# A change to a kernel

A Trainium2 kernel in raw Bass. Each change is traced through the code before it is run; then its result is given, and at the end why.

## The inputs

From the reference program:

~~~python
kernel_name = 'mk_seq_preln_d2_jaxref_r8_0d22b3'
~~~

The reference program's inputs, by name, type and shape:

~~~text
L0_attn_x: float32 [8, 512, 128]
L0_attn_Wq: float32 [128, 128]
L0_attn_Wk: float32 [128, 128]
L0_attn_Wv: float32 [128, 128]
L0_attn_Wbeta: float32 [128, 16]
L0_attn_Wg: float32 [128, 128]
L0_attn_Wout: float32 [128, 128]
L0_attn_ln_g: float32 [128]
L0_attn_ln_b: float32 [128]
L0_ffn_rw1: float32 [128, 512]
L0_ffn_rb1: float32 [512]
L0_ffn_rw2: float32 [512, 8]
L0_ffn_rb2: float32 [8]
L0_ffn_ew1: float32 [8, 128, 512]
L0_ffn_eb1: float32 [8, 512]
L0_ffn_ew2: float32 [8, 512, 128]
L0_ffn_eb2: float32 [8, 128]
L1_attn_ln_w: float32 [128]
L1_attn_ln_b: float32 [128]
L1_attn_Wq: float32 [128, 64]
L1_attn_Wk: float32 [128, 64]
L1_attn_Wv: float32 [128, 128]
L1_attn_gk_w1: float32 [128, 16]
L1_attn_gk_w2: float32 [16, 64]
L1_attn_gk_b2: float32 [64]
L1_attn_Wg: float32 [128, 128]
L1_attn_rms_w: float32 [8]
L1_attn_Wo: float32 [128, 128]
L1_attn_W1: float32 [128, 256]
L1_attn_b1: float32 [256]
L1_attn_W2: float32 [256, 128]
L1_attn_b2: float32 [128]
L1_ffn_router_w: float32 [128, 16]
L1_ffn_router_b: float32 [16]
L1_ffn_w1: float32 [16, 128, 256]
L1_ffn_b1: float32 [16, 256]
L1_ffn_w2: float32 [16, 256, 128]
L1_ffn_b2: float32 [16, 128]
~~~

## The kernel

This version passes the check below. Parts that the changes do not touch are left out, as marked.

~~~python
import concourse.bass as bass
from concourse import mybir
from contextlib import ExitStack
class Steps:
    def __init__(self, eng, sem):
        self.eng, self.sem, self.count = eng, sem, 0
    def done(self, ins):
        ins.then_inc(self.sem, 1)
        self.count += 1
        self.eng.wait_ge(self.sem, self.count)
class LoopSteps:
    def __init__(self, eng, sem, base, per_round):
        self.eng, self.sem, self.base, self.per_round, self.value = eng, sem, base, per_round, 0
    def round(self, r, earlier=0):
        self.value = r * self.per_round + (self.base + earlier)
    def done(self, ins):
        ins.then_inc(self.sem, 1)
        self.value = self.value + 1
        self.eng.wait_ge(self.sem, self.value)
def build(nc, I, out):
    f32, f16, i32, u32 = mybir.dt.float32, mybir.dt.float16, mybir.dt.int32, mybir.dt.uint32
    ALU = mybir.AluOpType
    ACT = mybir.ActivationFunctionType
    AX = mybir.AxisListType.X
    MUL, ADD, SUB, MAX = ALU.mult, ALU.add, ALU.subtract, ALU.max
    B, T, C = I["L0_attn_x"].shape
    NT = T // 128
    TILES = B * NT
    H = 16
    D = C // H
    DK = 4
    E0, TOP0, CAP, HC0 = 8, 2, 512, 4
    ROWS = E0 * CAP
    E1, TOP1, HC1 = 16, 4, 2
    EPS = 1e-5
    GATE_NORM = 16.0
    SCALE = 1024.0
    bts = bass.ts
    ctx = ExitStack()
    with ctx:
        def sb(name, shape, dt=f32):
            return ctx.enter_context(nc.sbuf_tensor(name, shape, dt))
        def sem(name):
            return ctx.enter_context(nc.semaphore(name))
        resid = sb("resid", [128, TILES, C])
        A = [sb(f"A{n}", [128, B * T]) for n in range(1, 8)]
        A1, A2, A3, A4, A5, A6, A7 = A
        scratch = sb("scratch", [128, 11 * 1024])
        def carve(k, n=1):
            return scratch[:, k * 1024:(k + n) * 1024]
# ... lines 51 to 62 left out
        epsc = sb("epsc", [128, 1])
# ... lines 64 to 83 left out
        var = sb("var", [128, TILES])
        rstd = sb("rstd", [128, TILES])
# ... lines 86 to 88 left out
        PS = ctx.enter_context(nc.psum_tensor("PS", [128, 8, 512], f32))
        def bank(n, k=1):
            return PS[:, n, :] if k == 1 else PS[:, n:n + k, :]
        disp = nc.dram_tensor("disp", (ROWS, C), f32).ap()
        eo_rows = nc.dram_tensor("eo_rows", (ROWS, C), f32).ap()
        HEAD = 4
        def at(n, k=0):
            return n + (HEAD + 1 - k)
        SIGNALS = {
# ... lines 98 to 116 left out
        def S(name):
            return signals[name]
        def start_signals(eng, who):
            for n in SIGNALS[who]:
                eng.sem_inc(S(n), HEAD)
# ... lines 122 to 132 left out
        s_dve, s_links = sem("dve_steps"), sem("dve_loop_steps")
# ... lines 134 to 136 left out
        def stage_end(eng, k):
            eng.drain().then_inc(stage_done, 1)
            eng.wait_ge(stage_done, 4 * (k + 1))
        def wait_apart(eng):
            eng.sem_inc(s_carried, 1)
        def skewed(eng, body):
            for b in range(2):
                body(b, b % 2, b == 0, False, 0)
            with eng.Fori(1, B // 2 - 1) as i:
                for u in range(2):
                    body(2 * i + u, u, False, False, i)
            for b in range(B - 2, B):
                body(b, b % 2, False, b == B - 1, b // 2)
        q0, k0, v0, sg0, bk0 = A1, A2, A3, A4, A5
        q_hl = A6[:, :].bitcast(f16).rearrange("p (s n) -> p s n", s=2)
        bk_hl = A7[:, :].bitcast(f16).rearrange("p (s n) -> p s n", s=2)
        o0 = A1
        xn5 = A3[:, :].rearrange("p (n c) -> p n c", c=C)
        eb2_rep = A2[:, 0:E0 * C].rearrange("p (e c) -> p e c", c=C)
        xd = A5[:, :].rearrange("p (n c) -> p n c", c=C)
# ... lines 157 to 171 left out
        def pair(k):
            return carve(k).rearrange("p (j t) -> p j t", j=2)
# ... lines 174 to 179 left out
        def halves(k):
            return [carve(k)[:, u * 512:(u + 1) * 512] for u in range(2)]
# ... lines 182 to 206 left out
        def routing(col, n, dt=f32):
            return [small[:, 512 * u + col:512 * u + col + n].bitcast(dt) if dt != f32
                    else small[:, 512 * u + col:512 * u + col + n] for u in range(2)]
        def by_expert(v):
            return v.rearrange("p (n e) -> p n e", e=E0)
# ... lines 212 to 227 left out
        def _(sp):
            xv = I["L0_attn_x"].rearrange("b (n p) c -> b p n c", p=128)
            for b in range(B):
                sp.dma_start(resid[:, b * NT:(b + 1) * NT, :], xv[b]).then_inc(s_x, 16)
            count = 0
            def load(dst, src):
                nonlocal count
                sp.dma_start(dst, src).then_inc(s_w, 16)
                count += 1
            def row(v, n=128):
                return v.rearrange("(a n) -> a n", n=n)
# ... lines 239 to 292 left out
            for b in range(B):
                sp.wait_ge(S("m1_acc"), at((b + 1) * E1 - 1))
                sp.dma_start(ov[b], resid[:, b * NT:(b + 1) * NT, :]).then_inc(s_out, 16)
            sp.wait_ge(s_out, 16 * B)
        @block.gpsimd
# ... lines 298 to 351 left out
            def additions(pre, v, pairs):
                for b in range(B):
                    for p in range(pairs):
                        n = b * pairs + p
                        pool.wait_ge(S(pre + "coef"), at(n))
                        pool.wait_ge(S(pre + "scanned"), at(n, 2))
                        pool.tensor_tensor(cbuf[p % 2], cs[p % 2],
                                           v[:, bts(b, T)].unsqueeze(1).to_broadcast([128, 2, T]),
                                           MUL).then_inc(S(pre + "c"), 1)
# ... lines 361 to 407 left out
        def _(act):
            A_ = nc.scalar.activation
            def norm_std(n):
                act.wait_ge(s_var, n + 1)
                A_(rstd[:, :], var[:, :], ACT.Sqrt, bias=epsc[:, 0:1]).then_inc(s_std, 1)
            start_signals(act, "act")
            act.wait_ge(s_const, 1)
# ... lines 415 to 419 left out
            def xT_copy(b, u):
                act.wait_ge(S("tr1"), at(b))
                act.wait_ge(S("proj_v"), at(b, 2))
                A_(xT[u], bank(u), ACT.Copy).then_inc(S("xT1"), 1)
            def stage1(b, u, first, last, i):
                c = bts(b, T)
                if not last:
# ... lines 427 to 443 left out
            act.wait_ge(S("ss_k"), at(B - 1))
            A_(nrm[:, 0:512], bank(0), ACT.Sqrt).then_inc(s_nrm, 1)
            A_(nrm[:, 512:1024], bank(1), ACT.Sqrt).then_inc(s_nrm, 1)
            for b in range(B):
                c = bts(b, T)
# ... lines 449 to 453 left out
            def outputs(pre, dst, b, u, pairs):
                act.wait_ge(S(pre + "acc"), at(b * pairs + pairs - 1))
                A_(dst[:, bts(b, T)], bank(6 + u), ACT.Copy).then_inc(S(pre + "o"), 1)
            def decays(b, u, first):
                for p in range(D // 2):
                    n = b * (D // 2) + p
                    act.wait_ge(S("r0_bk"), at(n))
                    act.wait_ge(S("r0_c"), at(n, 2))
                    act.wait_ge(S("r0_kk"), at(n, 2))
                    A_(cs[p % 2], bank(2 * (p % 2), 2), ACT.Copy).then_inc(S("r0_coef"), 1)
                    act.wait_ge(S("r0_kk"), at(n))
                    act.wait_ge(S("r0_scanned"), at(n, 2))
                    A_(decay[p % 2], kk[p % 2], ACT.Identity, scale=-1.0, bias=1.0).then_inc(S("r0_decay"), 1)
                    if p == 1 and not first:
                        outputs("r0_", o0, b - 1, 1 - u, D // 2)
# ... lines 469 to 480 left out
            act.wait_ge(S("o_var"), at(B - 1))
            A_(nrm[0:B, 0:512], bank(2)[0:B, :], ACT.Sqrt, bias=epsc[0:B, 0:1]).then_inc(s_nrm, 1)
            norm_std(1)
            stage_end(act, 4)
            def xT5_copy(b, u):
                act.wait_ge(S("xn5"), at(b))
                wait_apart(act)
                A_(xn5[:, bts(b, NT), :], xn[u], ACT.Copy).then_inc(S("xn5_kept"), 1)
                act.wait_ge(S("tr5"), at(b))
                A_(xT[u], bank(u), ACT.Copy).then_inc(S("xT5"), 1)
            def stage5(b, u, first, last, i):
                act.wait_ge(S("lg5_mm"), at(b, 2))
                for h in range(HC0):
                    act.wait_ge(S("hid5_mm"), at(b * HC0 + h))
                    A_(hid[u][:, h, :], bank(2 + h), ACT.Relu,
                       bias=cols[:, RB1 + h:RB1 + h + 1]).then_inc(S("hid5"), 1)
                if not last:
                    xT5_copy(b + 1, 1 - u)
            xT5_copy(0, 0)
            skewed(act, stage5)
            stage_end(act, 5)
            act.wait_ge(s_diff, 1)
            A_(tmpb[:, :], tmpa[:, :], ACT.Exp).then_inc(s_exp, 1)
            def xdT_copy(e):
                act.wait_ge(S("trd"), at(e))
                A_(xdT[e % 2], bank(e % 2), ACT.Copy).then_inc(S("xdT"), 1)
            def hidden0(e):
                act.wait_ge(S("m0_out_mm"), at(e, 2))
                for h in range(HC0):
                    n = e * HC0 + h
                    act.wait_ge(S("m0_hid_mm"), at(n))
                    A_(hid[e % 2][:, h, :], bank(2 + h), ACT.Relu,
                       bias=cols[:, EB1 + n:EB1 + n + 1]).then_inc(S("m0_hid"), 1)
            xdT_copy(0)
            xdT_copy(1)
            for e in range(E0):
                hidden0(e)
                if e < E0 - 2:
                    xdT_copy(e + 2)
            stage_end(act, 6)
            def deviations(b):
                for k in range(2):
                    act.wait_ge(S("x_var"), at(2 * b + k))
                    wait_apart(act)
                    A_(rstd[:, bts(b, NT)], var[:, bts(b, NT)], ACT.Sqrt, bias=epsc[:, 0:1]).then_inc(S("x_std"), 1)
            def hT_copy(b, u):
                act.wait_ge(S("tr7"), at(b))
                A_(hT1[:, bts(b, T)], bank(u), ACT.Identity, scale=cols[:, LNW1:LNW1 + 1],
                   bias=cols[:, LNB1:LNB1 + 1]).then_inc(S("hT7"), 1)
            def stage7(b, u, first, last, i):
                half = slice(64 * u, 64 * u + 64)
                act.wait_ge(S("g1_mm"), at(b))
                act.wait_ge(S("gk_mm"), at(b, 1))
                A_(g1s, bank(4)[0:16, :], ACT.Copy).then_inc(S("g1"), 1)
                act.wait_ge(S("g_mm7"), at(b))
                act.wait_ge(S("sg_7"), at(b, 2))
                A_(sgm[u], bank(3), ACT.Sigmoid).then_inc(S("sgm7"), 1)
                act.wait_ge(S("gk_mm"), at(b))
                A_(gate[half, bts(i, T)], bank(5)[half, :], ACT.Identity,
                   bias=cols[half, GKB:GKB + 1]).then_inc(S("gk_copied"), 1)
                if not last:
                    deviations(b + 1)
                    hT_copy(b + 1, 1 - u)
            deviations(0)
            hT_copy(0, 0)
            skewed(act, stage7)
            stage_end(act, 7)
            st = Steps(act, s_act)
            st.done(A_(ga, gate, ACT.Abs))
            st.done(A_(gb, ga, ACT.Exp, scale=-1.0))
            A_(ga, gb, ACT.Ln, bias=1.0).then_inc(s_ln, 1)
            act.wait_ge(s_log, 1)
            st.done(A_(gate, gb, ACT.Exp, scale=1.0 / GATE_NORM))
            A_(gate_hl[:, 0, :], gate, ACT.Copy).then_inc(s_high, 1)
            stage_end(act, 8)
            def keys(b, u, first):
                for p in range(DK // 2):
                    n = b * (DK // 2) + p
                    act.wait_ge(S("r1_k"), at(n))
                    act.wait_ge(S("r1_c"), at(n, 2))
                    A_(cs[p % 2], bank(0, 2), ACT.Copy).then_inc(S("r1_coef"), 1)
                    if p == 1 and not first:
                        outputs("r1_", o1, b - 1, 1 - u, DK // 2)
# ... lines 564 to 573 left out
            act.wait_ge(S("rms_mm"), at(B - 1))
            A_(nrm[:, 0:512], bank(0), ACT.Sqrt, scale=1.0 / D, bias=epsc[:, 0:1]).then_inc(s_nrm, 1)
            norm_std(2)
            stage_end(act, 10)
            def hT2_copy(b, u):
                act.wait_ge(S("tr11"), at(b))
                act.wait_ge(S("hid11_mm"), at(2 * b + 1, 4))
                A_(hT2[u], bank(u), ACT.Identity, scale=cols[:, LNW1:LNW1 + 1],
                   bias=cols[:, LNB1:LNB1 + 1]).then_inc(S("hT11"), 1)
            def stage11(b, u, first, last, i):
                act.wait_ge(S("mlp_mm"), at(b, 2))
                for h in range(2):
                    act.wait_ge(S("hid11_mm"), at(2 * b + h))
                    A_(hid[u][:, h, :], bank(2 + h), ACT.Gelu,
                       bias=cols[:, AB1 + h:AB1 + h + 1]).then_inc(S("hid11"), 1)
                if not last:
                    hT2_copy(b + 1, 1 - u)
# ... lines 591 to 594 left out
            def xs_copy(b, u):
                act.wait_ge(S("tr12"), at(b))
                act.wait_ge(S("lg12_mm"), at(b, 2))
                act.wait_ge(S("x_low"), at(b, 2))
                A_(xT[u], bank(u), ACT.Copy).then_inc(S("xs12"), 1)
                act.wait_ge(S("xs12"), at(b))
                A_(x_hl[:, 0, bts(b, T)], xT[u], ACT.Copy).then_inc(S("x_high"), 1)
            def stage12(b, u, first, last, i):
                if not last:
                    xs_copy(b + 1, 1 - u)
            xs_copy(0, 0)
            skewed(act, stage12)
            act.wait_ge(s_diff, 2)
            A_(coef1[:, :, :], logits, ACT.Exp).then_inc(s_exp, 1)
            stage_end(act, 12)
            def coefficients(b):
                act.wait_ge(S("m1_cT_mm"), at(b, 1))
                A_(cstage, coef1[:, bts(b, NT), :], ACT.Copy).then_inc(S("m1_cs"), 1)
                act.wait_ge(S("m1_cT_mm"), at(b))
                act.wait_ge(S("m1_bias_mm"), at(b, 1))
                A_(cT, bank(6)[0:E1, :], ACT.Copy).then_inc(S("m1_cT"), 1)
            with act.Fori(0, B) as b:
                for e in range(E1):
                    n = b * E1 + e
                    act.wait_ge(S("m1_low"), at(n, 2))
                    for h in range(HC1):
                        act.wait_ge(S("m1_hid_mm"), at(n * HC1 + h))
                        A_(h_full[e % 2][:, h * T:(h + 1) * T], bank((e * HC1 + h) % 4), ACT.Gelu, scale=1.0 / SCALE,
                           bias=cols[:, MB1 + e * HC1 + h:MB1 + e * HC1 + h + 1]).then_inc(S("m1_hid"), 1)
                    act.wait_ge(S("m1_hid"), at(n * HC1 + HC1 - 1))
                    act.wait_ge(S("m1_out_mm"), at(n, 4))
                    A_(h_high[e % 4], h_full[e % 2], ACT.Copy).then_inc(S("m1_high"), 1)
                    if e == 1:
                        coefficients(b)
            act.drain().then_inc(stage_done, 1)
        @block.vector
        def _(dve):
            V = nc.vector
            TT, TS, STT = V.tensor_tensor, V.tensor_scalar, V.scalar_tensor_tensor
            def tile_stats(src, b):
                for t in range(NT):
                    last = V.bn_stats(stats[:, b * NT + t, :], src[:, b * NT + t, :])
                return last
            def norm_scalars(st, n):
                me, mo, ve, vo = (stats[:, :, k] for k in (1, 4, 2, 5))
                TT(tmpb[:, :], me, mo, SUB)
                TT(var[:, :], ve, vo, ADD)
                st.done(TT(tmpa[:, :], me, mo, ADD))
                TS(mean[:, :], tmpa[:, :], 0.5, None, MUL)
                st.done(STT(out=tmpb[:, :], in0=tmpb[:, :], scalar=0.25, in1=tmpb[:, :], op0=MUL, op1=MUL))
                STT(out=var[:, :], in0=var[:, :], scalar=1.0 / C, in1=tmpb[:, :], op0=MUL, op1=ADD).then_inc(s_var, 1)
                dve.wait_ge(s_std, n + 1)
                st.done(V.reciprocal(rstd[:, :], rstd[:, :]))
            def normalise(dst, src, b):
                for t in range(NT):
                    g = b * NT + t
                    last = TS(dst(t), src[:, g, :], mean[:, bass.ds(g, 1)], rstd[:, bass.ds(g, 1)], SUB, MUL)
                return last
# ... lines 653 to 655 left out
            with dve.Fori(0, B) as b:
                tile_stats(resid, b).then_inc(S("stats0"), 1)
            dve.wait_ge(S("stats0"), at(B - 1))
            dve.wait_ge(s_const, 1)
# ... lines 660 to 669 left out
            stage_end(dve, 0)
            def xn_ahead(b, u, src, transposed, ready):
                dve.wait_ge(S(transposed), at(b, 2))
                normalise(lambda t: xn[u][:, t, :], src, b).then_inc(S(ready), 1)
            def stage1(b, u, first, last, i):
                c = bts(b, T)
                if not last:
                    xn_ahead(b + 1, 1 - u, resid, "tr1", "xn1")
                dve.wait_ge(S("sgm1"), at(b))
                TT(sg0[:, c], bank(5), sgm[u], MUL).then_inc(S("sg_1"), 1)
                dve.wait_ge(S("proj_v"), at(b))
                V.tensor_copy(v0[:, c], bank(4)).then_inc(S("v_copied"), 1)
# ... lines 682 to 684 left out
            for s in range(2):
                dve.wait_ge(s_nrm, s + 1)
                half = slice(512 * s, 512 * s + 512)
                st.done(TS(nrm[:, half], nrm[:, half], 1e-12, None, MAX))
                V.reciprocal(rn[:, half], nrm[:, half]).then_inc(s_rn, 1)
            for b in range(B):
                c = bts(b, T)
# ... lines 692 to 696 left out
            def beta_kk(b, p):
                n = b * (D // 2) + p
                dve.wait_ge(S("r0_coef"), at(n))
                dve.wait_ge(S("r0_decay"), at(n, 2))
                TT(kk[p % 2], cs[p % 2], k0[:, bts(b, T)].unsqueeze(1).to_broadcast([128, 2, T]),
                   MUL).then_inc(S("r0_kk"), 1)
            def scan(pre, n, p, decays):
                dve.wait_ge(S(pre + "c"), at(n))
                dve.wait_ge(S(pre + "prod"), at(n, 1))
                for j in range(2):
                    last = V.tensor_tensor_scan(out=state[:, j, :], data0=decays[:, j, :], data1=cbuf[p % 2][:, j, :],
                                                initial=0.0, op0=MUL, op1=ADD)
                last.then_inc(S(pre + "scanned"), 1)
            def read_out(pre, n, p):
                dve.wait_ge(S(pre + "scanned"), at(n))
                dve.wait_ge(S(pre + "q"), at(n))
                dve.wait_ge(S(pre + "acc"), at(n, 2))
                TT(prod[p % 2], bank(4, 2), state, MUL).then_inc(S(pre + "prod"), 1)
            def recur0(b, last):
                for p in range(D // 2):
                    n = b * (D // 2) + p
                    if p < D // 2 - 1:
                        beta_kk(b, p + 1)
                    elif not last:
                        beta_kk(b + 1, 0)
                    dve.wait_ge(S("r0_decay"), at(n))
                    scan("r0_", n, p, decay[p % 2])
                    read_out("r0_", n, p)
# ... lines 725 to 730 left out
            dve.wait_ge(s_nrm, 3)
            V.reciprocal(rn[0:B, 0:512], nrm[0:B, 0:512]).then_inc(s_rn, 1)
            def add_projection(b, dst, proj, added, stat):
                u = b % 2
                dve.wait_ge(S(proj), at(b))
                xs = dst[:, b * NT:(b + 1) * NT, :]
                TT(xs, xs, bank(5 + u).rearrange("p (n c) -> p n c", c=C), ADD).then_inc(S(added), 1)
                dve.wait_ge(S(added), at(b))
                tile_stats(dst, b).then_inc(S(stat), 1)
# ... lines 740 to 752 left out
            ROUTE, PLACE = 5, 5
            links = LoopSteps(dve, s_links, 0, ROUTE + PLACE)
            def route(b, u):
                links.round(b)
                dve.wait_ge(S("lg5_mm"), at(b))
                TT(lg5[u], bank(6)[:, 0:NT * E0].rearrange("p (n e) -> p n e", e=E0),
                   bcast[:, 0:E0].unsqueeze(1).to_broadcast([128, NT, E0]), ADD).then_inc(S("lg5_added"), 1)
                dve.wait_ge(S("lg5_added"), at(b))
                wait_apart(dve)
                for t in range(NT):
                    last = V.max(top5[u][:, t, :], lg5[u][:, t, :])
                links.done(last)
                links.done(V.tensor_copy(top0[:, :, bts(b, NT)], top5[u][:, :, 0:TOP0].rearrange("p n k -> p k n")))
                wait_apart(dve)
                for t in range(NT):
                    last = V.max_index(idx5[u][:, t, :], top5[u][:, t, :], lg5[u][:, t, :])
                links.done(last)
                links.done(V.tensor_copy(id5[u], idx5[u][:, :, 0:TOP0].rearrange("p n k -> p k n")))
                links.done(TT(oh5[u], iota[:, 0:E0].unsqueeze(1).unsqueeze(1).to_broadcast([128, TOP0, NT, E0]),
                              id5[u].unsqueeze(3).to_broadcast([128, TOP0, NT, E0]), ALU.is_equal))
                TT(picked[u].rearrange("p (n e) -> p n e", e=E0), oh5[u][:, 0], oh5[u][:, 1], ADD).then_inc(S("picked"), 1)
            def place_picks(b, u):
                links.round(b, ROUTE)
                dve.wait_ge(S("counts"), at(b))
                links.done(TT(place, by_expert(bank(7)[:, 0:NT * E0]),
                              carry.unsqueeze(1).to_broadcast([128, NT, E0]), ADD))
                TT(carry, carry, bank(7)[:, NT * E0:NT * E0 + E0], ADD).then_inc(S("placed"), 1)
                links.done(TT(placed, oh5[u], place.unsqueeze(1).to_broadcast([128, TOP0, NT, E0]), MUL))
                links.done(V.tensor_reduce(out=pos, in_=placed, axis=AX, op=ADD))
                TS(keep[:, :, bts(b, NT)], pos, float(CAP), None, ALU.is_lt)
                TS(over_cap, pos, float(CAP), float(ROWS), ALU.is_ge, MUL)
                links.done(TS(clipped, pos, float(CAP - 1), None, ALU.min))
                links.done(STT(out=row, in0=id5[u], scalar=float(CAP), in1=clipped, op0=MUL, op1=ADD))
                V.tensor_copy(slot[:, :, bts(b, NT)], row)
                TT(slot_to[:, :, bts(b, NT)], row, over_cap, ADD).then_inc(S("slots"), 1)
            def xn5_ahead(b, u):
                dve.wait_ge(S("xn5_kept"), at(b, 2))
                xn_ahead(b, u, resid, "tr5", "xn5")
            def stage5(b, u, first, last, i):
                if not last:
                    xn5_ahead(b + 1, 1 - u)
                if not first:
                    place_picks(b - 1, 1 - u)
                route(b, u)
            V.memset(carry, 0.0)
            xn5_ahead(0, 0)
            skewed(dve, stage5)
            place_picks(B - 1, 1)
            stage_end(dve, 5)
            TT(tmpa[:, :], top0[:, 1, :], top0[:, 0, :], SUB).then_inc(s_diff, 1)
            dve.wait_ge(s_eb2_mm, 1)
            V.tensor_copy(eb2_rep, bank(6, 2).rearrange("p k (e c) -> p (k e) c", c=C)).then_inc(s_eb2, 1)
            dve.wait_ge(s_exp, 1)
# ... lines 806 to 810 left out
            dve.wait_ge(s_eb2, 1)
            for e in range(E0):
                dve.wait_ge(S("m0_out_mm"), at(e))
                TT(eo[:, bts(e, NT), :], bank(6 + e % 2).rearrange("p (n c) -> p n c", c=C),
                   eb2_rep[:, e, :].unsqueeze(1).to_broadcast([128, NT, C]), ADD).then_inc(S("eo"), 1)
            stage_end(dve, 6)
            SCALARS = 4
            links7 = LoopSteps(dve, s_links, B * (ROUTE + PLACE), 2 + 2 * SCALARS)
            def batch_scalars(src, b, k):
                ts = bts(b, NT)
                wait_apart(dve)
                links7.done(tile_stats(src, b))
                TT(tmpb[:, ts], stats[:, ts, 1], stats[:, ts, 4], SUB)
                TT(var[:, ts], stats[:, ts, 2], stats[:, ts, 5], ADD)
                links7.done(TT(tmpa[:, ts], stats[:, ts, 1], stats[:, ts, 4], ADD))
                TS(mean[:, ts], tmpa[:, ts], 0.5, None, MUL)
                links7.done(STT(out=tmpb[:, ts], in0=tmpb[:, ts], scalar=0.25, in1=tmpb[:, ts], op0=MUL, op1=MUL))
                STT(out=var[:, ts], in0=var[:, ts], scalar=1.0 / C, in1=tmpb[:, ts], op0=MUL,
                    op1=ADD).then_inc(S("x_var"), 1)
                dve.wait_ge(S("x_std"), at(2 * b + k))
                wait_apart(dve)
                links7.done(V.reciprocal(rstd[:, ts], rstd[:, ts]))
            def z_ahead(b, u, i):
                links7.round(b)
                dve.wait_ge(s_gathered[u], 16 * TOP0 * NT * (i + 1))
                for k in range(TOP0):
                    for t in range(NT):
                        g = b * NT + t
                        last = STT(out=resid[:, g, :], in0=fetched[u][:, k, t, :], scalar=coef0[:, k, bass.ds(g, 1)],
                                   in1=resid[:, g, :], op0=MUL, op1=ADD)
                    if k < TOP0 - 1:
                        links7.done(last)
                last.then_inc(S("moe_added"), 1)
                dve.wait_ge(S("moe_added"), at(b))
                batch_scalars(resid, b, 0)
                links7.done(normalise(lambda t: z[:, b * NT + t, :], resid, b))
                batch_scalars(z, b, 1)
                dve.wait_ge(S("tr7"), at(b, 2))
                normalise(lambda t: xn[u][:, t, :], z, b).then_inc(S("xn7"), 1)
            def stage7(b, u, first, last, i):
                c = bts(b, T)
                if not last:
                    z_ahead(b + 1, 1 - u, i + u)
                dve.wait_ge(S("v_mm7"), at(b))
                V.tensor_copy(v1[:, c], bank(2)).then_inc(S("v_copied7"), 1)
                dve.wait_ge(S("sgm7"), at(b))
                TT(sg1[:, c], bank(3), sgm[u], MUL).then_inc(S("sg_7"), 1)
            z_ahead(0, 0, 0)
            skewed(dve, stage7)
            stage_end(dve, 7)
            st.done(TS(gm, gate, 0.0, None, ALU.min))
            dve.wait_ge(s_ln, 1)
            TT(gb, gm, ga, SUB).then_inc(s_log, 1)
            dve.wait_ge(s_high, 1)
# ... lines 865 to 873 left out
            dve.wait_ge(s_nrm, 4)
            V.reciprocal(rn[:, 0:512], nrm[:, 0:512]).then_inc(s_rn, 1)
            for b in range(B):
                u = b % 2
# ... lines 878 to 889 left out
            def mlp_add(b, u):
                xs, zs = resid[:, bts(b, NT), :], z[:, bts(b, NT), :]
                TT(xs, xs, zs, ADD).then_inc(S("x_z"), 1)
                dve.wait_ge(S("x_z"), at(b))
                TT(xs, xs, bcast[:, 24:152].unsqueeze(1).to_broadcast([128, NT, C]), ADD).then_inc(S("x_b2"), 1)
                dve.wait_ge(S("x_b2"), at(b))
                dve.wait_ge(S("mlp_mm"), at(b))
                TT(xs, xs, bank(4 + u).rearrange("p (n c) -> p n c", c=C), ADD).then_inc(S("mlp_added"), 1)
                dve.wait_ge(S("mlp_added"), at(b))
                tile_stats(resid, b).then_inc(S("stats11"), 1)
            def stage11(b, u, first, last, i):
                if not last:
                    xn_ahead(b + 1, 1 - u, z, "tr11", "xn11")
                if not first:
                    mlp_add(b - 1, 1 - u)
# ... lines 905 to 910 left out
            def over(v, E):
                return v.unsqueeze(2).to_broadcast([128, TILES, E])
            def one_hot(dst, k, E):
                return TT(dst, iota[:, 0:E].unsqueeze(1).to_broadcast([128, TILES, E]), over(idf[:, :, k], E), ALU.is_equal)
            def stage12(b, u, first, last, i):
                if not last:
                    xn_ahead(b + 1, 1 - u, resid, "tr12", "xn12")
                dve.wait_ge(S("x_high"), at(b))
                TT(x_hl[:, 1, bts(b, T)], xT[u], x_hl[:, 0, bts(b, T)], SUB).then_inc(S("x_low"), 1)
                dve.wait_ge(S("lg12_mm"), at(b))
                TT(logits[:, bts(b, NT), :], bank(6)[:, 0:NT * E1].rearrange("p (n e) -> p n e", e=E1),
                   bcast[:, 8:8 + E1].unsqueeze(1).to_broadcast([128, NT, E1]), ADD).then_inc(S("lg12_added"), 1)
# ... lines 923 to 951 left out
            with dve.Fori(0, B) as b:
                for e in range(E1):
                    n = b * E1 + e
                    dve.wait_ge(S("m1_out_mm"), at(n))
                    dve.wait_ge(S("m1_acc"), at(n, 1))
                    for t in range(NT):
                        g = b * NT + t
                        last = STT(out=resid[:, g, :], in0=bank(4 + e % 2)[:, t * C:(t + 1) * C],
                                   scalar=coef1[:, g, e:e + 1], in1=resid[:, g, :], op0=MUL, op1=ADD)
                    last.then_inc(S("m1_acc"), 1)
                    if e == 4:
                        dve.wait_ge(S("m1_acc"), at(n))
                        dve.wait_ge(S("m1_bias_mm"), at(b))
                        xs = resid[:, bts(b, NT), :]
                        TT(xs, xs, bank(7).rearrange("p (n c) -> p n c", c=C), ADD).then_inc(S("m1_bias"), 1)
                        dve.wait_ge(S("m1_bias"), at(b))
            dve.drain().then_inc(stage_done, 1)
        @block.tensor
        def _(pe):
            def mm(o, l, r, start=True, stop=True):
                return nc.tensor.matmul(o, l, r, start=start, stop=stop)
            def tile(v, t):
                return v[:, t * 128:(t + 1) * 128]
            def transposes(dst, src):
                for t in range(NT):
                    last = nc.tensor.transpose(tile(dst, t), src[:, t, :], ident[:, :])
                return last
            def tokens_out(dst, act_T, w):
                for t in range(NT):
                    last = mm(tile(dst, t), tile(act_T, t), w)
                return last
# ... lines 983 to 988 left out
            def transpose_ahead(b, u, ready, copied, done):
                pe.wait_ge(S(ready), at(b))
                pe.wait_ge(S(copied), at(b, 2))
                transposes(bank(u), xn[u]).then_inc(S(done), 1)
            def stage1(b, u, first, last, i):
                if not last:
                    transpose_ahead(b + 1, 1 - u, "xn1", "xT1", "tr1")
                pe.wait_ge(S("xT1"), at(b))
                for n, w, free, done in ((2, w_q, "q_copied", "proj_q"), (3, w_k, "k_copied", "proj_k"),
                                         (6, w_brep, "beta", "proj_b"), (5, w_g, "sg_1", "proj_g"),
                                         (4, w_v, "v_copied", "proj_v")):
                    pe.wait_ge(S(free), at(b, 1))
                    mm(bank(n), w[:, :], xT[u]).then_inc(S(done), 1)
# ... lines 1002 to 1015 left out
            stage_end(pe, 2)
            def picked_pair(dst, weights, src, b):
                for j in range(2):
                    for s in range(2):
                        last = mm(bank(dst + j), weights(j), src[:, s, bts(b, T)], start=s == 0, stop=s == 1)
                return last
            def beta_k(b, p):
                n = b * (D // 2) + p
                pe.wait_ge(S("r0_coef"), at(n, 2))
                picked_pair(2 * (p % 2), lambda j: pick[:, 2 * p + j, :], bk_hl, b).then_inc(S("r0_bk"), 1)
            def sum_up(pre, b, p, u, pairs):
                n = b * pairs + p
                pe.wait_ge(S(pre + "prod"), at(n))
                if p == 0:
                    pe.wait_ge(S(pre + "o"), at(b, 2))
                for j in range(2):
                    last = mm(bank(6 + u), ident[:, :], prod[p % 2][:, j, :],
                              start=p == 0 and j == 0, stop=p == pairs - 1 and j == 1)
                last.then_inc(S(pre + "acc"), 1)
            def recur0(b, u, first=False, last=False):
                P = D // 2
# ... lines 1037 to 1058 left out
            def variance(b):
                pe.wait_ge(S("o_sq"), at(b))
                mm(bank(2)[0:B, :], meanrow[:, 7 - b:15 - b], sq[b % 2],
                   start=b == 0, stop=b == B - 1).then_inc(S("o_var"), 1)
# ... lines 1063 to 1069 left out
            def project0(b):
                u = b % 2
                pe.wait_ge(S("yg_ready"), at(b))
                pe.wait_ge(S("x_added"), at(b, 2))
                tokens_out(bank(5 + u), yg[u], w_o[:, :]).then_inc(S("proj_o"), 1)
# ... lines 1075 to 1081 left out
            def count_picks(b, u):
                pe.wait_ge(S("picked"), at(b))
                pe.wait_ge(S("placed"), at(b, 1))
                N = NT * E0
                mm(bank(7)[:, 0:N], tri[:, :], picked[u], stop=False)
                for t in range(1, NT):
                    mm(bank(7)[:, t * E0:N], ones[:, :], picked[u][:, 0:N - t * E0], start=False, stop=t == NT - 1)
                for t in range(NT):
                    last = mm(bank(7)[:, N:N + E0], ones[:, :], picked[u][:, t * E0:(t + 1) * E0],
                              start=t == 0, stop=t == NT - 1)
                last.then_inc(S("counts"), 1)
            def stage5(b, u, first, last, i):
                pe.wait_ge(S("xT5"), at(b))
                for h in range(HC0):
                    pe.wait_ge(S("hid5"), at(b * HC0 + h, HC0))
                    mm(bank(2 + h), tile(w_r1, h), xT[u]).then_inc(S("hid5_mm"), 1)
                if not last:
                    transpose_ahead(b + 1, 1 - u, "xn5", "xT5", "tr5")
                if not first:
                    count_picks(b - 1, 1 - u)
                pe.wait_ge(S("hid5"), at(b * HC0 + HC0 - 1))
                pe.wait_ge(S("lg5_added"), at(b, 1))
                for t in range(NT):
                    for h in range(HC0):
                        last_mm = mm(bank(6)[:, t * E0:(t + 1) * E0], tile(hid[u][:, h, :], t), w_r2[:, h, :],
                                     start=h == 0, stop=h == HC0 - 1)
                last_mm.then_inc(S("lg5_mm"), 1)
            transpose_ahead(0, 0, "xn5", "xT5", "tr5")
            skewed(pe, stage5)
            count_picks(B - 1, 1)
            stage_end(pe, 5)
            def transpose_rows(e):
                pe.wait_ge(s_disp[e // 2], 16)
                pe.wait_ge(S("xdT"), at(e, 2))
                transposes(bank(e % 2), xd[:, bts(e, NT), :]).then_inc(S("trd"), 1)
            def hidden0(e):
                pe.wait_ge(S("xdT"), at(e))
                for h in range(HC0):
                    pe.wait_ge(S("m0_hid"), at(e * HC0 + h, HC0))
                    mm(bank(2 + h), e0w1[:, e, h * 128:(h + 1) * 128], xdT[e % 2]).then_inc(S("m0_hid_mm"), 1)
            def outputs0(e):
                pe.wait_ge(S("m0_hid"), at(e * HC0 + HC0 - 1))
                pe.wait_ge(S("eo"), at(e, 2))
                for t in range(NT):
                    for h in range(HC0):
                        last = mm(tile(bank(6 + e % 2), t), tile(hid[e % 2][:, h, :], t), e0w2[:, e, h, :],
                                  start=h == 0, stop=h == HC0 - 1)
                last.then_inc(S("m0_out_mm"), 1)
# ... lines 1130 to 1143 left out
            stage_end(pe, 6)
            def stage7(b, u, first, last, i):
                h_T = hT1[:, bts(b, T)]
                pe.wait_ge(S("hT7"), at(b))
                pe.wait_ge(S("g1"), at(b, 1))
                mm(bank(4)[0:16, :], u_gk1[:, :], h_T).then_inc(S("g1_mm"), 1)
                pe.wait_ge(S("v_copied7"), at(b, 1))
                mm(bank(2), u_v[:, :], h_T).then_inc(S("v_mm7"), 1)
                pe.wait_ge(S("sg_7"), at(b, 1))
                mm(bank(3), u_g[:, :], h_T).then_inc(S("g_mm7"), 1)
                pe.wait_ge(S("g1"), at(b))
                pe.wait_ge(S("gk_copied"), at(b, 1))
                mm(bank(5)[64 * u:64 * u + 64, :], u_gk2[:, :], g1s).then_inc(S("gk_mm"), 1)
                if not last:
                    transpose_ahead(b + 1, 1 - u, "xn7", "hT7", "tr7")
# ... lines 1159 to 1162 left out
            def recur1(b, half, u, first=False):
                P = DK // 2
# ... lines 1165 to 1192 left out
            def project1(b):
                u = b % 2
                pe.wait_ge(S("yg1_ready"), at(b))
                pe.wait_ge(S("z_added"), at(b, 2))
                tokens_out(bank(5 + u), yg[u], u_o[:, :]).then_inc(S("proj_o1"), 1)
# ... lines 1198 to 1204 left out
            def mlp_out(b, u):
                pe.wait_ge(S("hid11"), at(2 * b + 1))
                pe.wait_ge(S("mlp_added"), at(b, 2))
                for t in range(NT):
                    for h in range(2):
                        last = mm(tile(bank(4 + u), t), tile(hid[u][:, h, :], t), u_2[:, h, :],
                                  start=h == 0, stop=h == 1)
                last.then_inc(S("mlp_mm"), 1)
            def stage11(b, u, first, last, i):
                pe.wait_ge(S("hT11"), at(b))
                for h in range(2):
                    pe.wait_ge(S("hid11"), at(2 * b + h, 2))
                    mm(bank(2 + h), tile(u_1, h), hT2[u]).then_inc(S("hid11_mm"), 1)
                if not last:
                    transpose_ahead(b + 1, 1 - u, "xn11", "hT11", "tr11")
                if not first:
                    mlp_out(b - 1, 1 - u)
# ... lines 1222 to 1224 left out
            stage_end(pe, 11)
            def stage12(b, u, first, last, i):
                if not last:
                    transpose_ahead(b + 1, 1 - u, "xn12", "xs12", "tr12")
                pe.wait_ge(S("xs12"), at(b))
                pe.wait_ge(S("lg12_added"), at(b, 1))
                for t in range(NT):
                    last_mm = mm(bank(6)[:, t * E1:(t + 1) * E1], tile(xT[u], t), u_r[:, :])
                last_mm.then_inc(S("lg12_mm"), 1)
            transpose_ahead(0, 0, "xn12", "xs12", "tr12")
            skewed(pe, stage12)
            stage_end(pe, 12)
            PARTS = ((0, 0), (0, 1), (1, 0))
            def hidden1(b, e):
                for h in range(HC1):
                    n = (b * E1 + e) * HC1 + h
                    pe.wait_ge(S("m1_hid"), at(n, 4))
                    w = slice((e * HC1 + h) * 128, (e * HC1 + h) * 128 + 128)
                    for k, (sw, sx) in enumerate(PARTS):
                        last = mm(bank((e * HC1 + h) % 4), w1_hl[:, sw, w], x_hl[:, sx, bts(b, T)],
                                  start=k == 0, stop=k == len(PARTS) - 1)
                    last.then_inc(S("m1_hid_mm"), 1)
            def outputs1(b, e):
                n = b * E1 + e
                pe.wait_ge(S("m1_low"), at(n))
                pe.wait_ge(S("m1_acc"), at(n, 2))
                for t in range(NT):
                    for k, (sh, sw) in enumerate(PARTS):
                        for h in range(HC1):
                            w = slice((e * HC1 + h) * 128, (e * HC1 + h) * 128 + 128)
                            part = (h_high, h_low)[sh][e % 4][:, h * T + t * 128:h * T + t * 128 + 128]
                            last = mm(tile(bank(4 + e % 2), t), part, w2_hl[:, sw, w],
                                      start=k == 0 and h == 0, stop=k == len(PARTS) - 1 and h == HC1 - 1)
                last.then_inc(S("m1_out_mm"), 1)
            def bias_term(b):
                pe.wait_ge(S("m1_cs"), at(b))
                pe.wait_ge(S("m1_cT"), at(b, 1))
                for t in range(NT):
                    last = nc.tensor.transpose(tile(bank(6)[0:E1, :], t), cstage[:, t, :], ident[:, :])
                last.then_inc(S("m1_cT_mm"), 1)
            def all_experts(b, last_batch):
                for e in range(E1):
                    if e < E1 - 2:
                        hidden1(b, e + 2)
                    elif not last_batch:
                        hidden1(b + 1, e + 2 - E1)
                    outputs1(b, e)
                    if e == 1:
                        bias_term(b)
                    if e == 3:
                        pe.wait_ge(S("m1_cT"), at(b))
                        pe.wait_ge(S("m1_bias"), at(b, 1))
                        tokens_out(bank(7), cT, mb2[:, :]).then_inc(S("m1_bias_mm"), 1)
            hidden1(0, 0)
            hidden1(0, 1)
            with pe.Fori(0, B - 1) as b:
                all_experts(b, False)
            all_experts(B - 1, True)
            pe.drain().then_inc(stage_done, 1)
W_LOADS = 34
_INS = ["L0_attn_x", "L0_attn_Wq", "L0_attn_Wk", "L0_attn_Wv", "L0_attn_Wbeta", "L0_attn_Wg", "L0_attn_Wout",
# ... lines 1286 to 1290 left out
def kernel(**inputs):
# ... lines 1292 to 1297 left out
    for name in _INS:
        a = _np.ascontiguousarray(inputs[name])
        arrays["in_" + name] = a
        aps[name] = nc.dram_tensor("in_" + name, a.shape, _mybir.dt.from_np(a.dtype), kind="ExternalInput").ap()
    shape = inputs["L0_attn_x"].shape
    out = nc.dram_tensor("out_x", shape, _mybir.dt.float32, kind="ExternalOutput").ap()
# ... lines 1304 to 1307 left out
~~~

## The check

Each version is built for the chip and then run in the instruction-level simulator with its race detector on. The run must end, and the outputs must be finite and agree with the reference within bounds. A version can fail by a data race, a semaphore race, a deadlock, NaN or inf, wrong values, a read of memory that it has not written, or a refusal by the build. The simulator fills memory that was never written with NaN and refuses most reads of bytes that still belong to an earlier tile.

## Change 1, to the kernel above

~~~diff
--- before.py
+++ after.py
@@ -147,6 +147,8 @@
                     body(2 * i + u, u, False, False, i)
             for b in range(B - 2, B):
                 body(b, b % 2, False, b == B - 1, b // 2)
+        def there(b, k):
+            return not isinstance(b, int) or b + k < B
         q0, k0, v0, sg0, bk0 = A1, A2, A3, A4, A5
         q_hl = A6[:, :].bitcast(f16).rearrange("p (s n) -> p s n", s=2)
         bk_hl = A7[:, :].bitcast(f16).rearrange("p (s n) -> p s n", s=2)
@@ -488,15 +490,20 @@
                 A_(xn5[:, bts(b, NT), :], xn[u], ACT.Copy).then_inc(S("xn5_kept"), 1)
                 act.wait_ge(S("tr5"), at(b))
                 A_(xT[u], bank(u), ACT.Copy).then_inc(S("xT5"), 1)
-            def stage5(b, u, first, last, i):
+            def router_hidden(b, u):
                 act.wait_ge(S("lg5_mm"), at(b, 2))
                 for h in range(HC0):
                     act.wait_ge(S("hid5_mm"), at(b * HC0 + h))
                     A_(hid[u][:, h, :], bank(2 + h), ACT.Relu,
                        bias=cols[:, RB1 + h:RB1 + h + 1]).then_inc(S("hid5"), 1)
-                if not last:
-                    xT5_copy(b + 1, 1 - u)
+            def stage5(b, u, first, last, i):
+                if there(b, 1):
+                    router_hidden(b + 1, 1 - u)
+                if there(b, 2):
+                    xT5_copy(b + 2, u)
             xT5_copy(0, 0)
+            router_hidden(0, 0)
+            xT5_copy(1, 1)
             skewed(act, stage5)
             stage_end(act, 5)
             act.wait_ge(s_diff, 1)
@@ -518,11 +525,10 @@
                 if e < E0 - 2:
                     xdT_copy(e + 2)
             stage_end(act, 6)
-            def deviations(b):
-                for k in range(2):
-                    act.wait_ge(S("x_var"), at(2 * b + k))
-                    wait_apart(act)
-                    A_(rstd[:, bts(b, NT)], var[:, bts(b, NT)], ACT.Sqrt, bias=epsc[:, 0:1]).then_inc(S("x_std"), 1)
+            def deviations(b, k):
+                act.wait_ge(S("x_var"), at(2 * b + k))
+                wait_apart(act)
+                A_(rstd[:, bts(b, NT)], var[:, bts(b, NT)], ACT.Sqrt, bias=epsc[:, 0:1]).then_inc(S("x_std"), 1)
             def hT_copy(b, u):
                 act.wait_ge(S("tr7"), at(b))
                 A_(hT1[:, bts(b, T)], bank(u), ACT.Identity, scale=cols[:, LNW1:LNW1 + 1],
@@ -538,10 +544,15 @@
                 act.wait_ge(S("gk_mm"), at(b))
                 A_(gate[half, bts(i, T)], bank(5)[half, :], ACT.Identity,
                    bias=cols[half, GKB:GKB + 1]).then_inc(S("gk_copied"), 1)
-                if not last:
-                    deviations(b + 1)
+                if there(b, 1):
+                    deviations(b + 1, 1)
+                if there(b, 2):
+                    deviations(b + 2, 0)
+                if there(b, 1):
                     hT_copy(b + 1, 1 - u)
-            deviations(0)
+            deviations(0, 0)
+            deviations(0, 1)
+            deviations(1, 0)
             hT_copy(0, 0)
             skewed(act, stage7)
             stage_end(act, 7)
@@ -789,13 +800,14 @@
                 dve.wait_ge(S("xn5_kept"), at(b, 2))
                 xn_ahead(b, u, resid, "tr5", "xn5")
             def stage5(b, u, first, last, i):
-                if not last:
-                    xn5_ahead(b + 1, 1 - u)
+                if there(b, 2):
+                    xn5_ahead(b + 2, u)
                 if not first:
                     place_picks(b - 1, 1 - u)
                 route(b, u)
             V.memset(carry, 0.0)
             xn5_ahead(0, 0)
+            xn5_ahead(1, 1)
             skewed(dve, stage5)
             place_picks(B - 1, 1)
             stage_end(dve, 5)
@@ -814,9 +826,9 @@
                 TT(eo[:, bts(e, NT), :], bank(6 + e % 2).rearrange("p (n c) -> p n c", c=C),
                    eb2_rep[:, e, :].unsqueeze(1).to_broadcast([128, NT, C]), ADD).then_inc(S("eo"), 1)
             stage_end(dve, 6)
-            SCALARS = 4
-            links7 = LoopSteps(dve, s_links, B * (ROUTE + PLACE), 2 + 2 * SCALARS)
-            def batch_scalars(src, b, k):
+            COMBINE, MAKE_Z, MAKE_H = 4, 5, 1
+            links7 = LoopSteps(dve, s_links, B * (ROUTE + PLACE) + COMBINE, COMBINE + MAKE_Z + MAKE_H)
+            def variances(src, b):
                 ts = bts(b, NT)
                 wait_apart(dve)
                 links7.done(tile_stats(src, b))
@@ -827,11 +839,14 @@
                 links7.done(STT(out=tmpb[:, ts], in0=tmpb[:, ts], scalar=0.25, in1=tmpb[:, ts], op0=MUL, op1=MUL))
                 STT(out=var[:, ts], in0=var[:, ts], scalar=1.0 / C, in1=tmpb[:, ts], op0=MUL,
                     op1=ADD).then_inc(S("x_var"), 1)
+            def invert(b, k):
                 dve.wait_ge(S("x_std"), at(2 * b + k))
                 wait_apart(dve)
-                links7.done(V.reciprocal(rstd[:, ts], rstd[:, ts]))
-            def z_ahead(b, u, i):
-                links7.round(b)
+                links7.done(V.reciprocal(rstd[:, bts(b, NT)], rstd[:, bts(b, NT)]))
+            def combine(b, u, i):
+                links7.round(b, -COMBINE)
+                if not isinstance(b, int) or b:
+                    links7.round(b - 1, MAKE_Z)
                 dve.wait_ge(s_gathered[u], 16 * TOP0 * NT * (i + 1))
                 for k in range(TOP0):
                     for t in range(NT):
@@ -842,20 +857,33 @@
                         links7.done(last)
                 last.then_inc(S("moe_added"), 1)
                 dve.wait_ge(S("moe_added"), at(b))
-                batch_scalars(resid, b, 0)
+                variances(resid, b)
+            def make_z(b):
+                links7.round(b)
+                invert(b, 0)
                 links7.done(normalise(lambda t: z[:, b * NT + t, :], resid, b))
-                batch_scalars(z, b, 1)
+                variances(z, b)
+            def make_h(b, u):
+                links7.round(b, MAKE_Z + (COMBINE if there(b, 1) else 0))
+                invert(b, 1)
                 dve.wait_ge(S("tr7"), at(b, 2))
                 normalise(lambda t: xn[u][:, t, :], z, b).then_inc(S("xn7"), 1)
             def stage7(b, u, first, last, i):
                 c = bts(b, T)
-                if not last:
-                    z_ahead(b + 1, 1 - u, i + u)
+                if there(b, 1):
+                    make_z(b + 1)
+                if there(b, 2):
+                    combine(b + 2, u, i + 1)
+                if there(b, 1):
+                    make_h(b + 1, 1 - u)
                 dve.wait_ge(S("v_mm7"), at(b))
                 V.tensor_copy(v1[:, c], bank(2)).then_inc(S("v_copied7"), 1)
                 dve.wait_ge(S("sgm7"), at(b))
                 TT(sg1[:, c], bank(3), sgm[u], MUL).then_inc(S("sg_7"), 1)
-            z_ahead(0, 0, 0)
+            combine(0, 0, 0)
+            make_z(0)
+            combine(1, 1, 0)
+            make_h(0, 0)
             skewed(dve, stage7)
             stage_end(dve, 7)
             st.done(TS(gm, gate, 0.0, None, ALU.min))
@@ -1090,13 +1118,16 @@
                     last = mm(bank(7)[:, N:N + E0], ones[:, :], picked[u][:, t * E0:(t + 1) * E0],
                               start=t == 0, stop=t == NT - 1)
                 last.then_inc(S("counts"), 1)
-            def stage5(b, u, first, last, i):
+            def router_hidden(b, u):
                 pe.wait_ge(S("xT5"), at(b))
                 for h in range(HC0):
                     pe.wait_ge(S("hid5"), at(b * HC0 + h, HC0))
                     mm(bank(2 + h), tile(w_r1, h), xT[u]).then_inc(S("hid5_mm"), 1)
-                if not last:
-                    transpose_ahead(b + 1, 1 - u, "xn5", "xT5", "tr5")
+            def stage5(b, u, first, last, i):
+                if there(b, 1):
+                    router_hidden(b + 1, 1 - u)
+                if there(b, 2):
+                    transpose_ahead(b + 2, u, "xn5", "xT5", "tr5")
                 if not first:
                     count_picks(b - 1, 1 - u)
                 pe.wait_ge(S("hid5"), at(b * HC0 + HC0 - 1))
@@ -1107,6 +1138,8 @@
                                      start=h == 0, stop=h == HC0 - 1)
                 last_mm.then_inc(S("lg5_mm"), 1)
             transpose_ahead(0, 0, "xn5", "xT5", "tr5")
+            router_hidden(0, 0)
+            transpose_ahead(1, 1, "xn5", "xT5", "tr5")
             skewed(pe, stage5)
             count_picks(B - 1, 1)
             stage_end(pe, 5)
@@ -1235,6 +1268,7 @@
             skewed(pe, stage12)
             stage_end(pe, 12)
             PARTS = ((0, 0), (0, 1), (1, 0))
+            AHEAD = 3
             def hidden1(b, e):
                 for h in range(HC1):
                     n = (b * E1 + e) * HC1 + h
@@ -1264,10 +1298,10 @@
                 last.then_inc(S("m1_cT_mm"), 1)
             def all_experts(b, last_batch):
                 for e in range(E1):
-                    if e < E1 - 2:
-                        hidden1(b, e + 2)
+                    if e < E1 - AHEAD:
+                        hidden1(b, e + AHEAD)
                     elif not last_batch:
-                        hidden1(b + 1, e + 2 - E1)
+                        hidden1(b + 1, e + AHEAD - E1)
                     outputs1(b, e)
                     if e == 1:
                         bias_term(b)
@@ -1275,8 +1309,8 @@
                         pe.wait_ge(S("m1_cT"), at(b))
                         pe.wait_ge(S("m1_bias"), at(b, 1))
                         tokens_out(bank(7), cT, mb2[:, :]).then_inc(S("m1_bias_mm"), 1)
-            hidden1(0, 0)
-            hidden1(0, 1)
+            for e in range(AHEAD):
+                hidden1(0, e)
             with pe.Fori(0, B - 1) as b:
                 all_experts(b, False)
             all_experts(B - 1, True)
~~~

### Trace

1. The diff in order.
- `there(b, k)`: Python guard, true for a loop register, otherwise `b + k < B`.
- ACT stage 5: `router_hidden` runs one batch ahead, `xT5_copy` two; touches hid, xT, banks 0-5, `lg5_mm`, `hid5_mm`, `hid5`, `xn5_kept`, `xT5`.
- ACT stage 7: `deviations(b, k)` is split; touches var, rstd, `x_var`, `x_std`.
- DVE stage 5: `xn5_ahead` goes two ahead; touches xn.
- DVE stage 7: `z_ahead` becomes `combine`, `make_z`, `make_h`; touches `s_links` numbers, resid, z, mean, var, rstd, fetched.
- PE stage 5: `router_hidden` one ahead, `transpose_ahead` two.
- PE last stage: `AHEAD = 3` replaces a lead of 2 in `all_experts`; touches banks 0-3, `m1_hid`, `m1_hid_mm`.

2. Counting. `at(n, k)` is n + 5 - k, and each signal starts at HEAD = 4, so `at(n)` needs n+1 increments and `at(n, k)` needs n+1-k. Numbers below take B = 8 and NT = 4 where needed (the `7 - b:15 - b` slice suggests B = 8).

3. `there` in `skewed`: the head passes 0 and 1, the loop passes i = 1..2, b = 2..5, and the tail passes 6 and 7. In the loop b+2 reaches 7 at most. In the tail `there(6, 2)` and `there(7, 1)` are false. No index leaves range.

4. Stage 5, slot reuse. Does xn[u] get overwritten early? `xn5_ahead(b + 2, u)` waits `xn5_kept` at(b+2, 2) and `tr5` at(b+2, 2), so both readers of batch b have ended. Bank u: `transpose_ahead(b + 2, u)` waits `xT5` at(b+2, 2), the copy of batch b. xT[u]: ACT has met `hid5_mm` for all four h of batch b in `router_hidden(b)` before `xT5_copy(b + 2, u)`. hid[1-u]: `router_hidden(b + 1)` waits `lg5_mm` at(b+1, 2), so logits b-1 have ended. Banks 2-5: PE waits `hid5` at((b+1)*4+h, 4), the read of batch b. All closed by these waits.

5. Stage 5, is there a cycle? At trip b=0, PE `router_hidden(1)` needs `xT5` of 1 and `hid5` of 0, both in ACT's prologue. `transpose_ahead(2)` needs DVE's first act in trip 0. At trip b=3, `count_picks(2)` needs route(2), DVE's preceding trip; `place_picks(2)` comes after `xn5_ahead(5)`, so transpose(5) is not held by it. ACT's `router_hidden(4)` needs logits 2. At the tail, b=7 only counts, places and routes. The order is acyclic.

6. Stage 7, link numbers. `combine` makes 1 + 3 = 4 increments, `make_z` 1 + 1 + 3 = 5, `make_h` 1. With base 84: combine(0) starts at 80 and ends at 84; make_z(0) 84 to 89; combine(1) is reset by `links7.round(b - 1, MAKE_Z)` to 89 and ends at 93; make_h(0) 93 to 94. Trip 0: make_z(1) 94 to 99, combine(2) to 103, make_h(1) to 104. Middle, b=4: make_z(5) starts at 134, combine(6) at 139, make_h(5) at 143. Last, b=6: make_z(7) 154 to 159, then make_h(7) starts at 84+70+5 = 159 and ends at 160. The total of 160 matches the old 80 + 80.

7. Stage 7, `x_var` order: c0, z0, c1, z1, c2 gives indices 0, 1, 2, 3, 4, and ACT consumes (0,0), (0,1), (1,0), (1,1), (2,0) in that order. Could var or rstd of a batch be overwritten while in use? `variances(z, b)` follows `invert(b, 0)`, which waited for ACT's read; ACT's second write of rstd waits for `x_var` after the completed z normalisation. The interleaved combine of another batch uses another `bts` slice. The gather wait for batch b+2 is 16*TOP0*NT*(i+2), the right count for slot u. The Pool lines that gather are left out.

8. Stage 7 order: in trip b, make_h(b+1) waits ACT's `deviations(b + 1, 1)`, which follows g1, sgm7 and gk of batch b. Those need only DVE's v and sg copies of trip b-1. `deviations(b + 2, 0)` needs combine(b+2), placed before make_h. No cycle.

9. `AHEAD = 3`, banks. Expert e uses banks (2e+h)%4. `hidden1` waits `pe.wait_ge(S("m1_hid"), at(n, 4))`, so the reader four units back has ended and the write is safe. For b=0 the prologue issues experts 0, 1 and 2; expert 2, n=4, needs one `m1_hid` increment, expert 0 h=0. ACT supplies it after `m1_hid_mm` of expert 0. Passes.

10. Trip e=0: PE runs hidden1(0, 3), n = 6 and 7, needing `m1_hid` index 2 and 3, expert 1. ACT reaches expert 1: `m1_low` at(1, 2) is met at the start, `m1_out_mm` at(0, 4) too. Then outputs1(0, 0) waits `m1_low` of expert 0, produced from its `m1_high` on lines left out. The new lead adds no wait on it.

11. Trip e=1: PE runs hidden1(0, 4) first, n = 8: `m1_hid` value 8+5-4 = 9, that is five increments, index 4, expert 2 h=0. Does ACT get to expert 2? After expert 1, ACT meets `if e == 1: coefficients(b)`. It waits `m1_cT_mm` at(0, 1) = 4, met, copies cstage, then waits `act.wait_ge(S("m1_cT_mm"), at(b))` = 5.

12. Who raises `m1_cT_mm` to 5? Only `bias_term(0)`, called by PE at `if e == 1`, after hidden1(0, 4) and outputs1(0, 1) in PE program order. PE waits at hidden1(0, 4) for ACT's expert 2; ACT waits in `coefficients` for PE's `bias_term`. At that point `m1_hid` holds 4 + 4 = 8, short of 9, and `m1_cT_mm` holds 4, short of 5. Could a later matmul overtake the wait? The Trainium skill says TensorE pulls only LDWEIGHTS ahead and keeps MATMULs in program order, and ScalarE is strict FIFO; neither side can pass.

13. With the old lead of 2, trip e=1 issued hidden1(0, 3), needing index 2, expert 1, which ACT completes before `coefficients`. The cycle comes from the new lead alone, and it is met in batch 0.

14. Weighing: stages 5 and 7 close on their waits and link numbers, so the run should reach the last stage. There PE and ACT block each other on every schedule, independent of timing. The forecast is a hang; no certain earlier fault was found, and the left-out Pool lines cannot raise either semaphore in the place of ACT or PE as the signals are used here.

Verdict before the run: it deadlocks (chance of passing: 3 in 100).

### Result

The version deadlocked.

~~~text
DeadlockException: Deadlock detected!
simulate(): machine quiescent with 11 timeline(s) still parked — deadlock:
  Core 0: PE waits for ACT, ACT waits for PE.
  The program has branches, so an instruction said to be still to come may never run.
  Core 0: PE is stuck at I-8220 (Matmult, kernel.py:1000): m1_hid (Sem125) is 8 and must be >= 9. ACT I-2398 (Activation, kernel.py:633) adds 1 on each pass of its loop, and ACT is stuck in that loop at I-2441; 31 more instructions would add to it.
  Core 0: ACT is stuck at I-2441 (EventSemaphore, just before kernel.py:626): m1_cT_mm (Sem201) is 4 and must be >= 5. PE I-8266 (Matmult, kernel.py:1297) would add 1, but comes 38 instructions after I-8220, where PE is stuck; 1 more instruction would add to it.
  Core 0: SP is stuck at I-127 (DMACopy, kernel.py:297): m1_acc (Sem160) is 5 and must be >= 20. DVE I-5642 (TensorScalarPtr, kernel.py:987) adds 1 on each pass of its loop, and DVE is stuck in that loop at I-5652; 15 more instructions would add to it.
  Core 0: DVE is stuck at I-5652 (EventSemaphore, just before kernel.py:987): m1_out_mm (Sem203) is 5 and must be >= 6. PE I-8212 (Matmult, kernel.py:1000) adds 1 on each pass of its loop, and PE is stuck in that loop at I-8220; 31 more instructions would add to it.
  Core 0: PL is stuck at I-871 (EventSemaphore, just befo
~~~

## Trying a fix

Step 12 found this fault. In the message, PE I-8220 is hidden1(0, 4), wanting m1_hid 9 against 8; ACT I-2441 is the second wait of coefficients(0), wanting m1_cT_mm 5 against 4. SP and DVE starve behind them; the PL line is cut.

~~~diff
--- before.py
+++ after.py
@@ -636,5 +636,5 @@
                     act.wait_ge(S("m1_out_mm"), at(n, 4))
                     A_(h_high[e % 4], h_full[e % 2], ACT.Copy).then_inc(S("m1_high"), 1)
-                    if e == 1:
+                    if e == 2:
                         coefficients(b)
             act.drain().then_inc(stage_done, 1)
~~~

ACT now finishes expert 2 before coefficients, so m1_hid reaches 10 and hidden1(0, 4) passes; bias_term follows in trip 1. Expert 3, wanted in trip 2, needs nothing later, and m1_cT still precedes PE's use at e == 3. Counts, buffers and batch order stay the same. The left-out Pool lines and a fault in stages 5 or 7 that the deadlock kept unreported are the remaining risks, both small. Chance of passing: 90 in 100.

The patched version passed the check.

The run confirms that moving `coefficients` behind expert 2 breaks the cycle; the version was not run on a chip. The patch cures the fault: the waits stay and the lead of 3 is kept. `cstage` is now filled one expert later, and PE's `bias_term` waits for that. Calling `bias_term(b)` before `hidden1` in trip e = 1 would also break the cycle.

## Why change 1 failed

The deciding rule comes from the code: two engines block each other when each one's wait precedes, in its own program order, the increment that the other needs. Before the change the shorter lead protected these lines, since `hidden1` in trip e = 1 asked only for activations that ACT makes before `coefficients`. A chip would hang too; the Trainium skill's page on hangs names unsatisfiable semaphore waits as a cause.

The trace in hindsight. Steps 11 and 12 decided it, and the run bore them out.

Step 5 is false in "b=7 only counts, places and routes": PE also issues the logits matmuls of batch 7, ending in `lg5_mm`.

Step 8 is false in "Those need only DVE's v and sg copies of trip b-1": `g1_mm` also waits `hT7` of b, which needs `xn7` from `make_h(b)`. For b above 0 DVE issues that in trip b-1 as well, and for b = 0 in the prologue, so no cycle arises.

Steps 7 and 10 left the gathers and `m1_low` open, and step 14 assumed that left-out Pool lines raise neither semaphore. The message names ACT for `m1_hid` and PE for `m1_cT_mm`. The failing run reached the last stage, past stages 5 and 7, and the patched version passed the whole check with those stages as changed.

To carry over. When one engine's lead over another is lengthened, recompute each wait that it brings forward, and check that the other engine can supply it before reaching any wait on an increment that the first engine issues later.
